# A change to a kernel

A Trainium2 kernel in raw Bass. Each change is traced through the code before it is run; then its result is given, and at the end why.

## The inputs

From the reference program:

~~~python
kernel_name = 'mk_prb_d2_jaxref_r8_d4ea92'
~~~

The reference program's inputs, by name, type and shape:

~~~text
L0_attn_hidden_states: float32 [1, 1024, 512]
L0_attn_up_w: float32 [128, 512]
L0_attn_gate_w: float32 [128, 512]
L0_attn_local_point: float32 [128]
L0_attn_local_approx_output: float32 [512, 128]
L0_attn_fuse_weight: float32 [512, 128, 6]
L0_attn_discount_factor: float32 [6]
L0_attn_ffn_gate_w: float32 [1248, 512]
L0_attn_ffn_up_w: float32 [1248, 512]
L0_attn_ffn_down_w: float32 [512, 1248]
L0_ffn_W_base: float32 [512, 512]
L0_ffn_b_base: float32 [512]
L0_ffn_W_router: float32 [8, 512]
L0_ffn_b_router: float32 [8]
L0_ffn_lora_A: float32 [8, 512, 16]
L0_ffn_lora_B: float32 [8, 16, 512]
L1_attn_W_in: float32 [2048, 512]
L1_attn_conv_w: float32 [1024, 4]
L1_attn_conv_b: float32 [1024]
L1_attn_W_x: float32 [64, 1024]
L1_attn_W_dt: float32 [1024, 32]
L1_attn_b_dt: float32 [1024]
L1_attn_A_log: float32 [1024, 16]
L1_attn_D: float32 [1024]
L1_attn_W_out: float32 [512, 1024]
L1_ffn_w: float32 [512, 512]
L1_ffn_b: float32 [512]
L1_ffn_lora_a: float32 [512, 16]
L1_ffn_lora_b: float32 [16, 512]
~~~

## The kernel

This version passes the check below. Parts that the changes do not touch are left out, as marked.

~~~python
from contextlib import ExitStack
import concourse.bass as bass
from concourse import mybir
F32 = mybir.dt.float32
ALU = mybir.AluOpType
ACT = mybir.ActivationFunctionType
AX_X = mybir.AxisListType.X
P = 128
T = 1024
TB = 256
NB = T // TB
TC = TB // P
H = 512
KH = H // P
F = 1280
NF = F // P
# ... lines 17 to 20 left out
DI = 1024
NJ = DI // P
NS = 16
NH = NS // 2
NK = 2 * NJ
KC = 4
RT = 32
RX = 16
LORA_SCALE = 2.0
A_LOG_MAX = 80.0
SP_OPS = 10
FLOOR = -40.0
CW = 1024
UPG, BASE, GU, WXP, F1, WO, WX = 0, 1, 3, 13, 14, 16, 20
NCHUNK = 24
RING = 4
C_LORA_A, C_LORA_B, C_LAO, C_FUSE = 0, 512, 1024, 1536
C_ROUTER = C_FUSE + G * H
# ... lines 39 to 41 left out
V_LP, V_B0, V_CW, V_CB, V_BDT, V_D, V_B1 = 0, 1, 5, 37, 45, 53, 61
V_DISC, V_BR = 65, 71
# ... lines 44 to 146 stand in the diff
        def bank(name, shape=(P, 2, TB)):
            return ctx.enter_context(nc.psum_tensor(name, list(shape), F32))
        def sem(name):
            return ctx.enter_context(nc.semaphore(name))
# ... lines 151 to 158 stand in the diff
        cm = sb("cm", [P, G])
# ... lines 160 to 162 left out
        x_sb = sb("x_sb", [P, KH, TB])
        xn0 = sb("xn0", [P, KH, TB])
        sq = sb("sq", [P, KH, TB])
# ... lines 166 to 169 left out
        q = sb("q", [P, G, TB])
        z8 = sb("z8", [P, TC, E])
        zs = sb("zs", [P, TC, E])
# ... lines 173 to 185 stand in the diff
        xb = sb("xb", [P, TB])
        ee = sb("ee", [P, TB])
        ww = sb("ww", [P, TB])
        gs = sb("gs", [P, TB])
        gg = sb("gg", [P, 3, TB])
        dt = sb("dt", [P, 2, TB])
        du = sb("du", [P, 2, TB])
        e0 = sb("e0", [P, 2, NS])
        c0 = sb("c0", [P, 2, NH])
        hprev = sb("hprev", [P, NJ, NS])
# ... lines 196 to 204 stand in the diff
        mean_w = cst[:, K_MEAN:K_MEAN + P]
        rms_w = cst[:, K_RMS:K_RMS + P]
        inv_k = cst[:, K_INV:K_INV + E]
        lora_a = resw[:, C_LORA_A:C_LORA_A + KH * P].rearrange("p (k m) -> p k m", k=KH)
        lora_b = resw[:, C_LORA_B:C_LORA_B + H]
        lao = resw[:, C_LAO:C_LAO + H]
        fuse = resw[:, C_FUSE:C_FUSE + G * H].rearrange("p (g m) -> p g m", g=G)
        router = resw[:, C_ROUTER:C_ROUTER + KH * E].rearrange("p (k m) -> p k m", k=KH)
        a_log = resw[:, C_ALOG:C_ALOG + NJ * NS]
# ... lines 214 to 224 stand in the diff
        s_gatew = [sem("s_gatew0"), sem("s_gatew1")]
        s_basew, s_f1w, s_wo = sem("s_basew"), sem("s_f1w"), sem("s_wo")
        s_x = sem("s_x")
        s_mean = [sem("s_mean0"), sem("s_mean1")]
        s_xc = [sem("s_xc0"), sem("s_xc1")]
# ... lines 230 to 236 left out
        s_gu, s_gcl, s_sig, s_silu, s_h, s_down = (sem("s_gu"), sem("s_gcl"), sem("s_sig"), sem("s_silu"),
                                                  sem("s_h"), sem("s_down"))
        s_acc0, s_x1, s_keepx = sem("s_acc0"), sem("s_x1"), sem("s_keepx")
        s_winx, s_xpad, s_conv, s_csig, s_u, s_halo = (sem("s_winx"), sem("s_xpad"), sem("s_conv"), sem("s_csig"),
                                                       sem("s_u"), sem("s_halo"))
        s_ssm, s_ssq, s_rms, s_rr, s_bct = sem("s_ssm"), sem("s_ssq"), sem("s_rms"), sem("s_rr"), sem("s_bct")
        s_bc, s_bce = sem("s_bc"), sem("s_bce")
# ... lines 244 to 255 stand in the diff
            def ring_used(kind, i, c):
                sem_, n = {UPG: (s_ud, c + 1), BASE: (s_basew, 2 * c + i + 1), GU: (s_gu, NF * c + i + 1),
# ... lines 258 to 267 stand in the diff
                    elif kind == "dg_a":
                        after(sp, s_dg, NJ * c + i - 1)
                        sp.dma_start(gate_sb[:, i % 2, :], gate_w[i]).then_inc(s_gatew[i % 2], 16)
                    else:
                        if len(ahead) >= RING:
                            ring_used(*ahead[-RING])
                        slot = first % RING
# ... lines 275 to 292 stand in the diff
            pe.wait_ge(s_res, 16 * NRESDMA)
            def chunk(n, more=0):
                at = n[0] + more
                pe.wait_ge(s_chunk[at % RING], 16 * (at // RING + 1) + 16 * (N1 // RING) * n[1])
                return ring[:, at % RING, :]
            def mm(out, w, x, start, stop):
                return nc.tensor.matmul(out, w, x, start=start, stop=stop, skip_group_check=True)
            def norm_sum(l, c, out, src):
# ... lines 301 to 303 left out
            def step(s, i, c, t):
                if s in ("mean0", "mean1"):
                    l = int(s[-1])
# ... lines 307 to 316 stand in the diff
                    pe.wait_ge(s_sq[l], c + 1)
                    norm_sum(l, c, small[:, 1, :], sq).then_inc(s_var[l], 1)
# ... lines 319 to 342 left out
                elif s == "gu":
                    if i == 0:
                        pe.wait_ge(s_uds, 3 * c + 3)
# ... lines 346 to 360 stand in the diff
                            for mt in range(KH):
                                m = mm(acc[mt // 2][:, mt % 2, :], w[:, k, mt * P:(mt + 1) * P],
# ... lines 363 to 386 left out
                elif s == "winx":
                    pe.wait_ge(s_xn[1], c + 1)
# ... lines 389 to 399 stand in the diff
                    w_x = chunk(t).rearrange("p (k m) -> p k m", k=NJ)
# ... lines 401 to 404 left out
                elif s == "rms":
# ... lines 406 to 453 stand in the diff
                            for mt in range(KH):
                                m = mm(acc[mt // 2][:, mt % 2, :], w[:, k, mt * P:(mt + 1) * P],
                                       xn1[:, 2 * kk + k, :], kk == 0 and k == 0 and mt % 2 == 0, False)
# ... lines 457 to 473 stand in the diff
            V.memset(hprev[:, :, :], 0.0).then_inc(s_setup_dve, 1)
            V.memset(dA[:, :, :, 0:1], 0.0).then_inc(s_setup_dve, 1)
            V.memset(ones8[:, :], 1.0).then_inc(s_setup_dve, 1)
            V.memset(xpad[:, :, 0:KC - 1], 0.0).then_inc(s_halo, 1)
            dve.wait_ge(s_res, 16 * NRESDMA)
# ... lines 479 to 482 left out
            V.tensor_scalar(negA[:, :, :], negA[:, :, :], -1.0, None, ALU.mult).then_inc(s_setup_dve, 1)
            def step(s, i, c, _n):
                if s in ("mean0", "mean1"):
                    l = int(s[-1])
# ... lines 487 to 492 stand in the diff
                                    ALU.subtract).then_inc(s_xc[l], 1)
                elif s in ("var0", "var1"):
# ... lines 495 to 499 left out
                elif s == "router":
                    dve.wait_ge(s_router, c + 1)
                    at = SP_OPS * c
# ... lines 503 to 525 left out
                elif s == "power":
# ... lines 527 to 533 left out
                    for n, g in enumerate(range(MIN_ORDER, G)):
                        dve.wait_ge(s_pow, 9 * c + 7)
                        V.scalar_tensor_tensor(q[:, g, :], q[:, g, :], cm[:, g:g + 1], keep[:, :], ALU.mult,
                                               ALU.mult).then_inc(s_pow, 1)
                elif s == "experts":
                    dve.wait_ge(s_wt, c + 1)
# ... lines 540 to 551 stand in the diff
                    for mt in range(KH):
                        V.scalar_tensor_tensor(x_sb[:, mt, :], acc[mt // 2][:, mt % 2, :], vec(V_B0 + mt),
                                               x_sb[:, mt, :], ALU.add, ALU.add).then_inc(s_x1, 1)
                elif s == "conv":
                    dve.wait_ge(s_xpad, 4 * c + i + 1)
                    after(dve, s_u, NJ * c + 2 * i - 2 if i > 1 else NJ * c)
                    for tap in range(KC + 1):
                        for d in range(2):
# ... lines 560 to 569 left out
                            else:
                                V.tensor_scalar(acc_, acc_, FLOOR, None, ALU.max).then_inc(s_conv, 1)
                    if i == 3:
                        V.tensor_copy(xpad[:, :, 0:KC - 1], xpad[:, :, TB:TB + KC - 1]).then_inc(s_halo, 1)
                elif s == "rms":
# ... lines 575 to 587 stand in the diff
                    V.tensor_scalar(ww[:, :], ee[:, :], 1.0, None, ALU.add).then_inc(s_w, 1)
# ... lines 589 to 591 left out
                elif s == "dg_c":
                    dve.wait_ge(s_ln, NJ * c + i + 1)
                    V.scalar_tensor_tensor(xb[:, :], xb[:, :], 0.0, ww[:, :], ALU.max, ALU.add).then_inc(s_m, 1)
                elif s == "mul":
                    j, hn = i // 2, i % 2
                    dve.wait_ge(s_du, NJ * c + j + 1)
                    dve.wait_ge(s_bce, NK * c + 8 * hn + 4)
                    after(dve, s_red, NK * c + i - 3 if i > 3 else NK * c)
                    V.tensor_tensor(bs[:, i % 4, :, :], Bb[:, hn * NH:hn * NH + NH, :],
                                    du[:, j % 2, :].unsqueeze(1).to_broadcast([P, NH, TB]),
                                    ALU.mult).then_inc(s_mul, 1)
                    dve.wait_ge(s_e0, NJ * c + j + 1)
                    after(dve, s_hprev, NK * c)
                    V.tensor_tensor(c0[:, i % 2, :], e0[:, j % 2, hn * NH:hn * NH + NH],
                                    hprev[:, j, hn * NH:hn * NH + NH], ALU.mult).then_inc(s_c0, 1)
                elif s == "add0":
                    dve.wait_ge(s_c0, NK * c + i + 1)
                    dve.wait_ge(s_mul, NK * c + i + 1)
                    V.tensor_tensor(bs[:, i % 4, :, 0:1], bs[:, i % 4, :, 0:1], c0[:, i % 2, :].unsqueeze(2),
                                    ALU.add).then_inc(s_add0, 1)
                elif s == "scan":
                    dve.wait_ge(s_exp, NK * c + i + 1)
                    dve.wait_ge(s_add0, NK * c + i + 1)
# ... lines 615 to 638 stand in the diff
            act.preload_act_table_set("natural_log_exp_and_others")
            act.wait_ge(s_res, 16 * NRESDMA)
            A(cm[:, :], disc, ACT.Exp, scale=-1.0).then_inc(s_setup_act, 1)
            act.wait_ge(s_setup_dve, 4)
            A(negA[:, :, :], negA[:, :, :], ACT.Exp).then_inc(s_setup_act, 1)
            def sigmoid(out, src, sem_, at):
                A(out, src, ACT.Exp, scale=-1.0).then_inc(sem_, 1)
                act.wait_ge(sem_, at + 1)
                A(out, out, ACT.Ln, bias=1.0).then_inc(sem_, 1)
                act.wait_ge(sem_, at + 2)
# ... lines 649 to 662 stand in the diff
                    act.wait_ge(s_var[l], c + 1)
                    A(rstd[:, :], small[:, 1, :], ACT.Ln, bias=cst[:, K_EPS:K_EPS + 1]).then_inc(s_rstd[l], 1)
                    act.wait_ge(s_rstd[l], 2 * c + 1)
                    A(rstd[:, :], rstd[:, :], ACT.Exp, scale=-0.5).then_inc(s_rstd[l], 1)
# ... lines 667 to 673 left out
                elif s == "power":
                    act.wait_ge(s_pow, 9 * c + 7)
                    for g in range(MIN_ORDER):
                        A(q[:, g, :], q[:, g, :], ACT.Copy, scale=cm[:, g:g + 1]).then_inc(s_tay, 1)
                elif s == "experts":
                    act.wait_ge(s_lora, c + 1)
# ... lines 680 to 690 stand in the diff
                        act.wait_ge(s_conv, 40 * c + 10 * i + 9 + d)
# ... lines 692 to 694 left out
                elif s == "wx":
                    act.wait_ge(s_ssm, c + 1)
                    A(ssm, small[:, 0, :], ACT.Copy).then_inc(s_ssq, 1)
                    A(sq[:, 0, :], small[:, 0, :], ACT.Square).then_inc(s_ssq, 1)
                elif s == "rms":
                    act.wait_ge(s_rms, c + 1)
                    A(rr, small[:, 1, :], ACT.Ln, bias=cst[:, K_EPS + 1:K_EPS + 2]).then_inc(s_rr, 1)
# ... lines 702 to 715 stand in the diff
                    A(ee[:, :], ee[:, :], ACT.Exp, scale=-1.0).then_inc(s_e, 1)
                elif s == "dg_b":
                    act.wait_ge(s_gcg, NJ * c + i + 1)
                    after(act, s_gg, NJ * c + i)
                    sigmoid(gs[:, :], gg[:, i % 3, :], s_gsig, 3 * (NJ * c + i))
# ... lines 721 to 726 stand in the diff
                    act.wait_ge(s_setup_dve, 6)
                    if hn == 0:
                        after(act, s_c0, NK * c + 2 * j - 2 if j > 1 else NK * c)
                        A(e0[:, j % 2, :], negA[:, j, :], ACT.Exp, scale=dt[:, j % 2, 0:1]).then_inc(s_e0, 1)
                    after(act, s_scan, NK * c + i - 1 if i > 1 else NK * c)
                    for n in range(NH):
                        m = A(dA[:, i % 2, n, 1:TB], dt[:, j % 2, 1:TB], ACT.Exp,
                              scale=negA[:, j, hn * NH + n:hn * NH + n + 1])
# ... lines 735 to 752 stand in the diff
                        TT(u[:, j, :], cv[:, j % 4, :], cs[:, d, :], ALU.mult).then_inc(s_u, 1)
                elif s == "dg_b":
                    pool.wait_ge(s_gsig, 3 * (NJ * c + i) + 3)
                    TT(gg[:, i % 3, :], gg[:, i % 3, :], gs[:, :], ALU.mult).then_inc(s_gg, 1)
                elif s == "dg_c":
                    pool.wait_ge(s_m, NJ * c + i + 1)
                    after(pool, s_exp, NK * c + 2 * i - 2 if i > 1 else NK * c)
                    TT(dt[:, i % 2, :], xb[:, :], ee[:, :], ALU.subtract).then_inc(s_dt, 1)
                    pool.wait_ge(s_dt, NJ * c + i + 1)
                    after(pool, s_mul, NK * c + 2 * i - 2 if i > 1 else NK * c)
                    TT(du[:, i % 2, :], dt[:, i % 2, :], u[:, i, :], ALU.mult).then_inc(s_du, 1)
                elif s == "cmul":
                    j, hn = i // 2, i % 2
                    pool.wait_ge(s_hprev, NK * c + i + 1)
# ... lines 767 to 773 stand in the diff
    import concourse.bacc as _bacc
# ... lines 775 to 777 left out
    def rows(w, k):
        return w.reshape(k, P, -1).transpose(1, 0, 2).reshape(P, -1)
# ... lines 780 to 786 left out
    down = wide(a[_L0A + "ffn_down_w"], F).T
    base, w1, wo = a[_L0F + "W_base"].T, a[_L1F + "w"].T, a[_L1A + "W_out"].T
    w_in = a[_L1A + "W_in"].T
    chunks = np.zeros((NCHUNK, P, CW), f32)
    chunks[UPG] = rows(np.concatenate([a[_L0A + "up_w"].T, a[_L0A + "gate_w"].T], 1), KH)
# ... lines 792 to 796 left out
    chunks[WXP] = rows(wide(a[_L1A + "W_x"].T, P), NJ)
    for i in range(4):
# ... lines 799 to 805 stand in the diff
    res[:, C_LAO:C_LAO + H] = a[_L0A + "local_approx_output"].T
    res[:, C_FUSE:C_FUSE + G * H] = a[_L0A + "fuse_weight"].transpose(1, 2, 0).reshape(P, G * H)
# ... lines 808 to 820 left out
    cst = np.zeros((P, NCONST), f32)
    cst[:, K_ID:K_ID + P] = np.eye(P)
    cst[:, K_MEAN:K_MEAN + P] = 1.0 / H
    for lo, n in ((0, RT), (RT, NS), (RT + NS, NS)):
        cst[lo:lo + n, K_RMS + lo:K_RMS + lo + n] = 1.0 / n
    cst[:, K_INV:K_INV + E] = 1.0 / np.arange(1, E + 1)
# ... lines 827 to 833 stand in the diff
    args = [nc.dram_tensor(k, w.shape, F32, kind="ExternalInput").ap() for k, w in arrays.items()]
    out = nc.dram_tensor("out_t", (P, KH, T), F32, kind="ExternalOutput").ap()
# ... lines 836 to 839 left out
~~~

## The check

Each version is built for the chip and then run in the instruction-level simulator with its race detector on. The run must end, and the outputs must be finite and agree with the reference within bounds. A version can fail by a data race, a semaphore race, a deadlock, NaN or inf, wrong values, a read of memory that it has not written, or a refusal by the build. The simulator fills memory that was never written with NaN and refuses most reads of bytes that still belong to an earlier tile.

## Change 1, to the kernel above

~~~diff
--- before.py
+++ after.py
@@ -44,103 +44,106 @@
 NRES = C_VEC + V_BR + E
 K_ID, K_MEAN, K_RMS, K_INV, K_EPS = 0, 128, 256, 384, 392
 NCONST = 394
-def scan_order():
+def scan_slots():
     slots = []
     for k in range(NK):
-        j, early, late = k // 2, [], []
-        early.append(("add0", k))
+        j = k // 2
+        early = [("add0", k), ("scan", k)]
         if k % 2 == 0 and j + 1 < NJ:
             early.append(("dg_a", j + 1))
+        if k:
+            early.append(("fold", k - 1))
+        early += [("save", k), ("cmul", k)]
         if k + 1 < NK:
             early += [("exp", k + 1), ("mul", k + 1)]
-        early += [("scan", k), ("cmul", k)]
+        late = []
         if k % 2 == 0 and j + 1 < NJ:
             late += [("dg_b", j + 1), ("dg_c", j + 1)]
+        if k % 2 and k < NK - 3 or k == NK - 4:
+            late += [("skip", jj) for jj in ([j] if k < NK - 4 else [NJ - 2, NJ - 1])]
         if k >= 2:
             late.append(("red", k - 2))
             if k % 2:
                 late.append(("fin", (k - 3) // 2))
         slots.append((early, late))
-    slots.append(([("red", NK - 2), ("red", NK - 1), ("fin", NJ - 1)], []))
     return slots
-def layer0_order():
-    out = [("mean0", 0, 4), ("var0", 0, 4), ("router", 0, 4), ("updelta", 0, 8), ("lora", 0, 4), ("power", 0, 0),
-           ("experts", 0, 2), ("gu", 0, 8), ("base", 0, 16), ("gu", 1, 8), ("hmul", 0, 0)]
+SCAN_END = [("fold", NK - 1), ("red", NK - 2), ("red", NK - 1), ("fin", NJ - 1)]
+OUT_STEPS = [("prev", "wout", i, 8, 0) for i in range(4)] + [("prev", "out", 0, 0, 0), ("prev", "store", 0, 0, 0)]
+FFN1_STEPS = [("", "ffn1a", 0, 4, 0), ("", "ffn1", 0, 20, 0), ("", "keepx", 0, 0, 0)]
+def layer0_steps():
+    out = [("xload", 0, 6), ("mean0", 0, 8), ("var0", 0, 8), ("router", 0, 4), ("updelta", 0, 8), ("lora", 0, 4),
+           ("power", 0, 0), ("gu", 0, 8), ("base", 0, 16), ("experts", 0, 2), ("gu", 1, 8), ("gu", 2, 8), ("hmul", 0, 0)]
     for f in range(NF):
-        out.append(("down", f, 4))
-        if f + 2 < NF:
-            out.append(("gu", f + 2, 8))
+        if f + 3 < NF:
+            out.append(("gu", f + 3, 8))
         if f + 1 < NF:
             out.append(("hmul", f + 1, 0))
-    out += [("taylor", 0, 28), ("loraout", 0, 4), ("x1", 0, 0)]
-    return out
-def phase_a(with_layer0):
-    slots, rest = scan_order(), layer0_order() if with_layer0 else []
-    total, done, out = sum(w for _, _, w in rest) or 1, 0, []
-    for k, (early, late) in enumerate(slots):
-        out += early
-        while rest and (done < total * (k + 1) / NK or k >= NK - 1):
-            s, i, w = rest.pop(0)
-            done += w
-            out.append(("next", s, i))
-        out += late
-    return out
-def pre_order():
-    out = []
+        out.append(("down", f, 4))
+    return [("next",) + s + (0,) for s in out + [("taylor", 0, 28), ("loraout", 0, 4), ("x1", 0, 0)]]
+def pre_steps():
+    out = [("mean1", 0, 6, NK - 4), ("var1", 0, 6, 0)]
     for c in range(4):
-        out.append(("winx", c))
+        out.append(("winx", c, 8, 0))
         if c:
-            out.append(("conv", c - 1))
+            out.append(("conv", c - 1, 0, 0))
         if c > 1:
-            out.append(("csilu", c - 2))
-    out += [("conv", 3), ("csilu", 2), ("csilu", 3), ("wx", 0), ("rms", 0), ("dg_a", 0)]
-    out += [("bc", i) for i in range(4)] + [("dg_b", 0), ("dg_c", 0)] + [("bc", i) for i in range(4, 8)]
-    out += [("keepx", 0)]
-    out += [("exp", 0), ("mul", 0)] + [("bc", i) for i in range(8, 16)]
-    return out
-PROLOGUE = ([("next", s, i) for s, i, _ in layer0_order()] + [("next", "mean1", 0), ("next", "var1", 0)]
-            + [("next",) + s for s in pre_order()])
-OUT_STEPS = [("ffn1a", 0), ("ffn1", 0), ("next", "mean1", 0), ("wout", 0), ("wout", 1), ("next", "var1", 0),
-             ("wout", 2), ("wout", 3), ("out", 0)]
-BODY = ([("next", "xload", 0)] + phase_a(True) + OUT_STEPS + [("next",) + s for s in pre_order()] + [("store", 0)])
-LAST = phase_a(False) + [s for s in OUT_STEPS if s[0] != "next"] + [("store", 0)]
+            out.append(("csilu", c - 2, 0, 0))
+    out += [("conv", 3, 0, 0), ("csilu", 2, 0, 0), ("csilu", 3, 4, 0), ("wx", 0, 8, 0), ("rms", 0, 4, 0)]
+    out += [("dg_a", 0, 2, NK - 1), ("bc", 0, 8, 0), ("dg_b", 0, 0, 0), ("bc", 1, 8, 0), ("dg_c", 0, 0, 0),
+            ("exp", 0, 0, 0), ("mul", 0, 0, 0), ("bc", 2, 8, 0), ("bc", 3, 8, 0)]
+    return [("next",) + s for s in out]
+def spread(steps):
+    total, done, out, rest = sum(s[3] for s in steps), 0, [], list(steps)
+    for k, (early, late) in enumerate(scan_slots()):
+        out += [("",) + s for s in early]
+        while rest and rest[0][4] <= k and (done < total * (k + 1) / NK or k == NK - 1):
+            w = rest.pop(0)
+            done += w[3]
+            out.append(w[:3])
+        out += [("",) + s for s in late]
+    assert not rest
+    return out + [("",) + s for s in SCAN_END]
+PROLOGUE = [s[:3] for s in layer0_steps()[1:] + pre_steps()]
+FIRST = spread(FFN1_STEPS + layer0_steps() + pre_steps())
+BODY = spread(OUT_STEPS + FFN1_STEPS + layer0_steps() + pre_steps())
+LAST = spread(OUT_STEPS + FFN1_STEPS) + [("",) + s[1:3] for s in OUT_STEPS]
+WHICH = {"next": 1, "": 0, "prev": -1}
 def streamed(order):
     out = []
-    for s in order:
-        nxt = s[0] == "next"
-        s, i = (s[1:] if nxt else s)[:2]
+    for which, s, i in order:
+        d = WHICH[which]
         if s in ("updelta", "wx"):
-            out.append(({"updelta": UPG, "wx": WXP}[s], 0, nxt))
+            out.append(({"updelta": UPG, "wx": WXP}[s], 0, d))
         elif s in ("base", "ffn1"):
-            out += [({"base": BASE, "ffn1": F1}[s], kk, nxt) for kk in range(2)]
+            out += [({"base": BASE, "ffn1": F1}[s], kk, d) for kk in range(2)]
         elif s in ("gu", "wout", "winx"):
-            out.append(({"gu": GU, "wout": WO, "winx": WX}[s], i, nxt))
+            out.append(({"gu": GU, "wout": WO, "winx": WX}[s], i, d))
         elif s in ("down", "dg_a"):
-            out.append((s, i, nxt))
+            out.append((s, i, d))
     return out
 def in_ring(order):
     return [c for c in streamed(order) if c[0] not in ("down", "dg_a")]
-def run(eng, step):
+def run(eng, stretch):
+    stretch(PROLOGUE, 0, -1, 0)
+    stretch(FIRST, N0, 0, 0)
+    with eng.Fori(1, NB - 1) as b:
+        stretch(BODY, N0 + N1, b, b - 1)
+    stretch(LAST, N0 + N1 + N2 * (NB - 2), NB - 1, 0)
+def stepper(step):
     def stretch(order, first, b, turns):
-        n = first
         for s in order:
-            nxt = s[0] == "next"
-            step(s[-2], s[-1], b + 1 if nxt else b, (n, turns))
-            n += len(in_ring([s]))
-    stretch(PROLOGUE, 0, -1, 0)
-    stretch(BODY, N0, 0, 0)
-    with eng.Fori(1, NB - 1) as b:
-        stretch(BODY, N0, b, b)
-    stretch(LAST, N0 + N1 * (NB - 1), NB - 1, 0)
-N0, N1 = len(in_ring(PROLOGUE)), len(in_ring(BODY))
-assert N1 % RING == 0
+            step(s[1], s[2], b + WHICH[s[0]], (first, turns))
+            first += len(in_ring([s]))
+    return stretch
+N0, N1, N2 = len(in_ring(PROLOGUE)), len(in_ring(FIRST)), len(in_ring(BODY))
+assert N2 % RING == 0 and in_ring(FIRST)[-RING:] == in_ring(BODY)[-RING:]
 def bc_rows(i):
     part, r = i // 4, 2 * (i % 4)
     return (part // 2) * NH + r, part % 2
 def after(eng, sem, n):
     if not isinstance(n, int) or n > 0:
         eng.wait_ge(sem, n)
-def build(nc, xT, chunks, down_w, gate_w, res, wdt, lb1, consts, outT):
+def build(nc, xT, chunks, down_w, gate_w, res, lb1, consts, outT):
     with ExitStack() as ctx:
         def sb(name, shape):
             return ctx.enter_context(nc.sbuf_tensor(name, shape, F32))
@@ -151,8 +154,7 @@
         ring = sb("ring", [P, RING, CW])
         resw = sb("resw", [P, NRES])
         down_sb = sb("down_sb", [P, 2, H])
-        gate_sb = sb("gate_sb", [P, 2, H])
-        wdt_sb = sb("wdt_sb", [RT, DI])
+        gate_sb = sb("gate_sb", [P, 2, H + P])
         lb1_sb = sb("lb1_sb", [RX, H])
         cst = sb("cst", [P, NCONST])
         negA = sb("negA", [P, NJ, NS])
@@ -173,13 +175,14 @@
         tau = sb("tau", [P, TC])
         wrep = sb("wrep", [P, TC, P])
         hw = sb("hw", [P, TB])
-        gcl = sb("gcl", [P, 2, TB])
-        sig = sb("sig", [P, 2, TB])
+        gcl = sb("gcl", [P, 3, TB])
+        sig = sb("sig", [P, 3, TB])
         h = sb("h", [P, 3, TB])
         xres = sb("xres", [P, KH, TB])
         xn1 = sb("xn1", [P, KH, TB])
         xpad = sb("xpad", [P, NJ, TB + KC - 1])
         u = sb("u", [P, NJ, TB])
+        z = sb("z", [P, NJ, TB])
         bct = sb("bct", [P, TB])
         Bb = sb("Bb", [P, NS, TB])
         Cb = sb("Cb", [P, NS, TB])
@@ -196,9 +199,9 @@
         dA = sb("dA", [P, 2, NH, TB])
         bs = sb("bs", [P, 4, NH, TB])
         fa = sb("fa", [P, TB])
-        ha = sb("ha", [RX, TB])
         cv, cs = q[:, 0:4, :], sig
         ssm, rr = h[:, 0, :], h[:, 1, :]
+        ha = hw[0:RX, :]
         def vec(i, rows=P):
             return resw[0:rows, C_VEC + i:C_VEC + i + 1]
         ident = cst[:, K_ID:K_ID + P]
@@ -214,11 +217,11 @@
         la1 = resw[:, C_LA1:C_LA1 + KH * RX].rearrange("p (k m) -> p k m", k=KH)
         disc = resw[:, C_VEC + V_DISC:C_VEC + V_DISC + G]
         b_router = resw[:, C_VEC + V_BR:C_VEC + V_BR + E]
-        pair = [bank("pair0"), bank("pair1")]
+        pair = [bank("pair0"), bank("pair1"), bank("pair2")]
         acc = [bank("acc0"), bank("acc1")]
         ybank = bank("ybank")
         small = bank("small")
-        side = [bank("side0"), bank("side1")]
+        side = bank("side")
         s_res, s_setup_act, s_setup_dve = sem("s_res"), sem("s_setup_act"), sem("s_setup_dve")
         s_chunk = [sem(f"s_chunk{i}") for i in range(RING)]
         s_downw = [sem("s_downw0"), sem("s_downw1")]
@@ -244,12 +247,12 @@
         s_dg, s_xb, s_gcg, s_e, s_w, s_ln, s_m = (sem("s_dg"), sem("s_xb"), sem("s_gcg"), sem("s_e"), sem("s_w"),
                                                   sem("s_ln"), sem("s_m"))
         s_dt, s_du, s_gsig, s_gg = sem("s_dt"), sem("s_du"), sem("s_gsig"), sem("s_gg")
-        s_e0, s_exp, s_c0, s_mul, s_add0, s_scan, s_hprev, s_cmul, s_red, s_fa, s_z = (
+        s_e0, s_exp, s_c0, s_mul, s_add0, s_scan, s_hprev, s_cmul, s_fold, s_skip, s_red, s_fa, s_z = (
             sem("s_e0"), sem("s_exp"), sem("s_c0"), sem("s_mul"), sem("s_add0"), sem("s_scan"), sem("s_hprev"),
-            sem("s_cmul"), sem("s_red"), sem("s_fa"), sem("s_z"))
-        s_ffn1a, s_ha, s_ffn1, s_acc1, s_out, s_store = (sem("s_ffn1a"), sem("s_ha"), sem("s_ffn1"), sem("s_acc1"),
-                                                         sem("s_out"), sem("s_store"))
-        NRESDMA = 4
+            sem("s_cmul"), sem("s_fold"), sem("s_skip"), sem("s_red"), sem("s_fa"), sem("s_z"))
+        s_ffn1a, s_ha, s_ffn1, s_out, s_store = (sem("s_ffn1a"), sem("s_ha"), sem("s_ffn1"), sem("s_out"),
+                                                 sem("s_store"))
+        NRESDMA = 3
         block = ctx.enter_context(nc.Block())
         @block.sync
         def _(sp):
@@ -258,10 +261,10 @@
                            WXP: (s_ssm, c + 1), F1: (s_f1w, 2 * c + i + 1), WO: (s_wo, 4 * c + i + 1),
                            WX: (s_winx, 4 * c + i + 1)}[kind]
                 sp.wait_ge(sem_, n)
-            def load(order, first, b, before):
+            def loads(order, first, b, before):
                 ahead = list(before)
-                for kind, i, nxt in streamed(order):
-                    c = b + 1 if nxt else b
+                for kind, i, d in streamed(order):
+                    c = b + d
                     if kind == "down":
                         after(sp, s_down, NF * c + i - 1)
                         sp.dma_start(down_sb[:, i % 2, :], down_w[i]).then_inc(s_downw[i % 2], 16)
@@ -275,18 +278,14 @@
                         sp.dma_start(ring[:, slot, :], chunks[kind + i]).then_inc(s_chunk[slot], 16)
                         ahead.append((kind, i, c))
                         first += 1
-            def tail(order, b):
-                return [(kind, i, b + 1 if nxt else b) for kind, i, nxt in in_ring(order)][-RING:]
+            def stretch(order, first, b, _turns):
+                before = {id(PROLOGUE): [], id(FIRST): PROLOGUE}.get(id(order), BODY)
+                loads(order, first, b, [(kind, i, b - 1 + d) for kind, i, d in in_ring(before)][-RING:])
             sp.dma_start(x_sb[:, :, :], xT[:, :, 0:TB]).then_inc(s_x, 16)
             sp.dma_start(cst[:, :], consts).then_inc(s_res, 16)
             sp.dma_start(resw[:, :], res).then_inc(s_res, 16)
-            sp.dma_start(wdt_sb[:, :], wdt).then_inc(s_res, 16)
             sp.dma_start(lb1_sb[:, :], lb1).then_inc(s_res, 16)
-            load(PROLOGUE, 0, -1, [])
-            load(BODY, N0, 0, tail(BODY, -1))
-            with sp.Fori(1, NB - 1) as b:
-                load(BODY, N0, b, tail(BODY, b - 1))
-            load(LAST, N0 + N1 * (NB - 1), NB - 1, tail(BODY, NB - 2))
+            run(sp, stretch)
             sp.wait_ge(s_store, 16 * NB)
         @block.tensor
         def _(pe):
@@ -307,10 +306,9 @@
                     src = x_sb
                     if l == 0:
                         pe.wait_ge(s_x, 16 * c + 16)
-                        after(pe, s_bct, c)
+                        after(pe, s_ha, c)
                     else:
                         pe.wait_ge(s_x1, KH * c + KH)
-                        after(pe, s_ha, c)
                     norm_sum(l, c, small[:, 0, :], src).then_inc(s_mean[l], 1)
                 elif s in ("var0", "var1"):
                     l = int(s[-1])
@@ -346,15 +344,15 @@
                     elif i == 1:
                         pe.wait_ge(s_hw, c + 1)
                     else:
-                        pe.wait_ge(s_h, NF * c + i - 1)
+                        after(pe, s_h, NF * c + i - 2 if i > 2 else NF * c)
                     w = chunk(t).rearrange("p (k m) -> p k m", k=KH)
                     for half in range(2):
                         for k in range(KH):
-                            m = mm(pair[i % 2][:, half, :], w[:, k, half * P:(half + 1) * P], xn0[:, k, :],
+                            m = mm(pair[i % 3][:, half, :], w[:, k, half * P:(half + 1) * P], xn0[:, k, :],
                                    k == 0, k == KH - 1)
                     m.then_inc(s_gu, 1)
                 elif s == "base":
-                    after(pe, s_out, KH * c - KH)
+                    after(pe, s_keepx, KH * c)
                     for kk in range(2):
                         w = chunk(t, kk).rearrange("p (k m) -> p k m", k=2)
                         for k in range(2):
@@ -389,11 +387,11 @@
                     if i >= 2:
                         pe.wait_ge(s_xpad, 4 * c + i - 1)
                     else:
-                        after(pe, s_gcg, NJ * c)
+                        pe.wait_ge(s_h, NF * c + NF)
                     w = chunk(t).rearrange("p (k m) -> p k m", k=KH)
                     for half in range(2):
                         for k in range(KH):
-                            m = mm(side[i % 2][:, half, :], w[:, k, half * P:(half + 1) * P], xn1[:, k, :],
+                            m = mm(pair[i % 2][:, half, :], w[:, k, half * P:(half + 1) * P], xn1[:, k, :],
                                    k == 0, k == KH - 1)
                     m.then_inc(s_winx, 1)
                 elif s == "wx":
@@ -406,48 +404,43 @@
                     pe.wait_ge(s_ssq, 2 * c + 2)
                     mm(small[:, 1, :], rms_w, sq[:, 0, :], True, True).then_inc(s_rms, 1)
                 elif s == "bc":
-                    if i < 2:
-                        pe.wait_ge(s_h, NF * c + NF)
-                        pe.wait_ge(s_bct, c + 1)
-                    else:
-                        pe.wait_ge(s_bce, NK * c + i - 1)
-                    for half in range(2):
-                        n, which = bc_rows(i)
-                        row = RT + NS * which + n + half
-                        m = mm(pair[i % 2][:, half, :], cst[:, K_ID + row:K_ID + row + 1].to_broadcast([P, P]),
-                               bct[:, :], True, True)
-                    m.then_inc(s_bc, 1)
+                    for r in range(4 * i, 4 * i + 4):
+                        if r < 2:
+                            pe.wait_ge(s_bct, c + 1)
+                            pe.wait_ge(s_xpad, 4 * c + 4)
+                        else:
+                            pe.wait_ge(s_bce, NK * c + r - 1)
+                        for half in range(2):
+                            n, which = bc_rows(r)
+                            row = RT + NS * which + n + half
+                            m = mm(pair[r % 2][:, half, :],
+                                   cst[:, K_ID + row:K_ID + row + 1].to_broadcast([P, P]), bct[:, :], True, True)
+                        m.then_inc(s_bc, 1)
                 elif s == "dg_a":
                     pe.wait_ge(s_bct, c + 1)
-                    if i < 2:
-                        pe.wait_ge(s_xpad, 4 * c + 4)
-                    else:
-                        pe.wait_ge(s_gcg, NJ * c + i - 1)
-                        pe.wait_ge(s_xb, NJ * c + i - 1)
-                    mm(side[i % 2][:, 0, :], wdt_sb[:, i * P:(i + 1) * P], bct[0:RT, :], True, True)
+                    after(pe, s_gcg, NJ * c + i)
+                    after(pe, s_xb, NJ * c + i)
                     pe.wait_ge(s_gatew[i % 2], 16 * (NJ // 2) * c + 16 * (i // 2 + 1))
+                    mm(side[:, 0, :], gate_sb[0:RT, i % 2, H:H + P], bct[0:RT, :], True, True)
                     for k in range(KH):
-                        m = mm(side[i % 2][:, 1, :], gate_sb[:, i % 2, k * P:(k + 1) * P], xn1[:, k, :],
+                        m = mm(side[:, 1, :], gate_sb[:, i % 2, k * P:(k + 1) * P], xn1[:, k, :],
                                k == 0, k == KH - 1)
                     m.then_inc(s_dg, 1)
                 elif s == "red":
                     j, hn = i // 2, i % 2
-                    pe.wait_ge(s_cmul, NK * c + i + 1)
+                    pe.wait_ge(s_fold, NK * c + i + 1)
                     if hn == 0:
                         after(pe, s_fa, NJ * c + j)
-                    for n in range(NH):
+                    for n in range(NH // 2):
                         m = mm(ybank[:, 0, :], ident, bs[:, i % 4, n, :], hn == 0 and n == 0,
-                               hn == 1 and n == NH - 1)
+                               hn == 1 and n == NH // 2 - 1)
                     m.then_inc(s_red, 1)
                 elif s == "ffn1a":
                     for k in range(KH):
                         m = mm(small[0:RX, 0, :], la1[:, k, :], xn1[:, k, :], k == 0, k == KH - 1)
                     m.then_inc(s_ffn1a, 1)
                 elif s == "ffn1":
-                    if isinstance(c, int) and c == NB - 1:
-                        pe.wait_ge(s_out, KH * c)
-                    else:
-                        pe.wait_ge(s_x1, KH * c + 2 * KH)
+                    after(pe, s_out, KH * c)
                     for kk in range(2):
                         w = chunk(t, kk).rearrange("p (k m) -> p k m", k=2)
                         for k in range(2):
@@ -457,17 +450,21 @@
                         m.then_inc(s_f1w, 1)
                     pe.wait_ge(s_ha, c + 1)
                     for mt in range(KH):
-                        m = mm(acc[mt // 2][:, mt % 2, :], lb1_sb[:, mt * P:(mt + 1) * P], ha[:, :], False, False)
+                        m = mm(acc[mt // 2][:, mt % 2, :], lb1_sb[:, mt * P:(mt + 1) * P], ha, False, True)
                     m.then_inc(s_ffn1, 1)
                 elif s == "wout":
+                    if isinstance(c, int) and c == NB - 1:
+                        pe.wait_ge(s_keepx, KH * c + KH)
+                    else:
+                        pe.wait_ge(s_x1, KH * c + 2 * KH)
                     pe.wait_ge(s_z, NJ * c + 2 * i + 2)
                     w = chunk(t).rearrange("p (k m) -> p k m", k=2)
                     for k in range(2):
                         for mt in range(KH):
-                            m = mm(acc[mt // 2][:, mt % 2, :], w[:, k, mt * P:(mt + 1) * P], u[:, 2 * i + k, :],
-                                   False, i == 3 and k == 1)
+                            m = mm(acc[mt // 2][:, mt % 2, :], w[:, k, mt * P:(mt + 1) * P], z[:, 2 * i + k, :],
+                                   i == 0 and k == 0 and mt % 2 == 0, i == 3 and k == 1)
                     m.then_inc(s_wo, 1)
-            run(pe, step)
+            run(pe, stepper(step))
         @block.vector
         def _(dve):
             V = nc.vector
@@ -487,6 +484,7 @@
                     xn = (xn0, xn1)[l]
                     dve.wait_ge(s_mean[l], c + 1)
                     if l == 1:
+                        after(dve, s_dg, NJ * c)
                         after(dve, s_ffn1, c)
                     V.tensor_tensor(xn[:, :, :], x_sb[:, :, :],
                                     small[:, 0, :].unsqueeze(1).to_broadcast([P, KH, TB]),
@@ -540,12 +538,12 @@
                     V.tensor_tensor(hw[:, :], pair[1][:, 1, :], hw[:, :], ALU.mult).then_inc(s_hw, 1)
                 elif s == "gu":
                     dve.wait_ge(s_gu, NF * c + i + 1)
-                    after(dve, s_h, NF * c + i - 1 if i > 1 else NF * c)
-                    V.tensor_scalar(gcl[:, i % 2, :], pair[i % 2][:, 0, :], FLOOR, None, ALU.max).then_inc(s_gcl, 1)
+                    after(dve, s_h, NF * c + i - 2 if i > 2 else NF * c)
+                    V.tensor_scalar(gcl[:, i % 3, :], pair[i % 3][:, 0, :], FLOOR, None, ALU.max).then_inc(s_gcl, 1)
                 elif s == "hmul":
                     dve.wait_ge(s_silu, NF * c + i + 1)
                     after(dve, s_down, NF * c + i - 2 if i > 2 else NF * c)
-                    V.tensor_tensor(h[:, i % 3, :], gcl[:, i % 2, :], pair[i % 2][:, 1, :],
+                    V.tensor_tensor(h[:, i % 3, :], gcl[:, i % 3, :], pair[i % 3][:, 1, :],
                                     ALU.mult).then_inc(s_h, 1)
                 elif s == "x1":
                     dve.wait_ge(s_acc0, c + 1)
@@ -575,13 +573,16 @@
                     dve.wait_ge(s_rr, 2 * c + 2)
                     V.tensor_tensor(bct[:, :], ssm, rr, ALU.mult).then_inc(s_bct, 1)
                 elif s == "keepx":
-                    after(dve, s_store, 16 * c)
-                    V.tensor_copy(xres[:, :, :], x_sb[:, :, :]).then_inc(s_keepx, 1)
+                    dve.wait_ge(s_ffn1, c + 1)
+                    after(dve, s_out, KH * c)
+                    for mt in range(KH):
+                        V.scalar_tensor_tensor(xres[:, mt, :], acc[mt // 2][:, mt % 2, :], vec(V_B1 + mt),
+                                               x_sb[:, mt, :], ALU.add, ALU.add).then_inc(s_keepx, 1)
                 elif s == "dg_a":
                     dve.wait_ge(s_dg, NJ * c + i + 1)
                     dve.wait_ge(s_xb, NJ * c + i + 1)
                     after(dve, s_z, NJ * c + i - 2 if i > 2 else NJ * c)
-                    V.tensor_scalar(gg[:, i % 3, :], side[i % 2][:, 1, :], FLOOR, None, ALU.max).then_inc(s_gcg, 1)
+                    V.tensor_scalar(gg[:, i % 3, :], side[:, 1, :], FLOOR, None, ALU.max).then_inc(s_gcg, 1)
                 elif s == "dg_b":
                     dve.wait_ge(s_e, 2 * NJ * c + 2 * i + 2)
                     after(dve, s_m, NJ * c + i)
@@ -615,24 +616,30 @@
                     flat = bs[:, i % 4, :, :].rearrange("p n t -> p (n t)")
                     V.tensor_tensor_scan(flat, dA[:, i % 2, :, :].rearrange("p n t -> p (n t)"), flat, 0.0, ALU.mult,
                                          ALU.add).then_inc(s_scan, 1)
+                elif s == "save":
                     dve.wait_ge(s_scan, NK * c + i + 1)
                     V.tensor_copy(hprev[:, i // 2, (i % 2) * NH:(i % 2) * NH + NH].unsqueeze(2),
                                   bs[:, i % 4, :, TB - 1:TB]).then_inc(s_hprev, 1)
+                elif s == "fold":
+                    dve.wait_ge(s_cmul, NK * c + i + 1)
+                    half = NH // 2
+                    V.tensor_tensor(bs[:, i % 4, 0:half, :], bs[:, i % 4, 0:half, :], bs[:, i % 4, half:, :],
+                                    ALU.add).then_inc(s_fold, 1)
                 elif s == "fin":
                     dve.wait_ge(s_red, NK * c + 2 * i + 2)
                     after(dve, s_z, NJ * c + i)
-                    V.scalar_tensor_tensor(fa[:, :], u[:, i, :], vec(V_D + i), ybank[:, 0, :], ALU.mult,
-                                           ALU.add).then_inc(s_fa, 1)
+                    dve.wait_ge(s_skip, NJ * c + i + 1)
+                    V.tensor_tensor(fa[:, :], z[:, i, :], ybank[:, 0, :], ALU.add).then_inc(s_fa, 1)
                     dve.wait_ge(s_fa, NJ * c + i + 1)
                     dve.wait_ge(s_gg, NJ * c + i + 1)
-                    V.tensor_tensor(u[:, i, :], fa[:, :], gg[:, i % 3, :], ALU.mult).then_inc(s_z, 1)
+                    V.tensor_tensor(z[:, i, :], fa[:, :], gg[:, i % 3, :], ALU.mult).then_inc(s_z, 1)
                 elif s == "out":
                     dve.wait_ge(s_wo, 4 * c + 4)
-                    dve.wait_ge(s_keepx, c + 1)
+                    dve.wait_ge(s_keepx, KH * c + KH)
                     for mt in range(KH):
-                        V.scalar_tensor_tensor(xres[:, mt, :], acc[mt // 2][:, mt % 2, :], vec(V_B1 + mt),
-                                               xres[:, mt, :], ALU.add, ALU.add).then_inc(s_out, 1)
-            run(dve, step)
+                        V.tensor_tensor(sq[:, mt, :], acc[mt // 2][:, mt % 2, :], xres[:, mt, :],
+                                        ALU.add).then_inc(s_out, 1)
+            run(dve, stepper(step))
         @block.scalar
         def _(act):
             A = nc.scalar.activation
@@ -649,14 +656,16 @@
                 A(out, out, ACT.Exp, scale=-1.0).then_inc(sem_, 1)
             def step(s, i, c, _n):
                 if s == "xload":
-                    act.wait_ge(s_keepx, c)
+                    act.wait_ge(s_keepx, KH * c)
                     act.dma_start(x_sb[:, :, :], xT[:, :, bass.ds(c * TB, TB)]).then_inc(s_x, 16)
                 elif s == "store":
                     act.wait_ge(s_out, KH * c + KH)
-                    act.dma_start(outT[:, :, bass.ds(c * TB, TB)], xres[:, :, :]).then_inc(s_store, 16)
+                    act.dma_start(outT[:, :, bass.ds(c * TB, TB)], sq[:, :, :]).then_inc(s_store, 16)
                 elif s in ("mean0", "mean1"):
                     l = int(s[-1])
                     act.wait_ge(s_xc[l], c + 1)
+                    if l == 0:
+                        after(act, s_store, 16 * c - 16)
                     A(sq[:, :, :], (xn0, xn1)[l][:, :, :], ACT.Square).then_inc(s_sq[l], 1)
                 elif s in ("var0", "var1"):
                     l = int(s[-1])
@@ -680,11 +689,11 @@
                     A(hw[:, :], pair[1][:, 0, :], ACT.Copy).then_inc(s_wt, 1)
                 elif s == "gu":
                     act.wait_ge(s_gcl, NF * c + i + 1)
-                    sigmoid(sig[:, i % 2, :], gcl[:, i % 2, :], s_sig, 3 * (NF * c + i))
+                    sigmoid(sig[:, i % 3, :], gcl[:, i % 3, :], s_sig, 3 * (NF * c + i))
                 elif s == "winx":
                     act.wait_ge(s_winx, 4 * c + i + 1)
                     act.wait_ge(s_halo, c + 1)
-                    A(xpad[:, 2 * i:2 * i + 2, KC - 1:], side[i % 2][:, :, :], ACT.Copy).then_inc(s_xpad, 1)
+                    A(xpad[:, 2 * i:2 * i + 2, KC - 1:], pair[i % 2][:, :, :], ACT.Copy).then_inc(s_xpad, 1)
                 elif s == "csilu":
                     for d in range(2):
                         j = 2 * i + d
@@ -702,14 +711,15 @@
                     act.wait_ge(s_rr, 2 * c + 1)
                     A(rr, rr, ACT.Exp, scale=-0.5).then_inc(s_rr, 1)
                 elif s == "bc":
-                    n, which = bc_rows(i)
-                    act.wait_ge(s_bc, NK * c + i + 1)
-                    after(act, s_cmul if which else s_mul, NK * c)
-                    A((Cb if which else Bb)[:, n:n + 2, :], pair[i % 2][:, :, :], ACT.Copy).then_inc(s_bce, 1)
+                    for r in range(4 * i, 4 * i + 4):
+                        n, which = bc_rows(r)
+                        act.wait_ge(s_bc, NK * c + r + 1)
+                        after(act, s_cmul if which else s_mul, NK * c - 1 + i // 2)
+                        A((Cb if which else Bb)[:, n:n + 2, :], pair[r % 2][:, :, :], ACT.Copy).then_inc(s_bce, 1)
                 elif s == "dg_a":
                     act.wait_ge(s_dg, NJ * c + i + 1)
                     after(act, s_dt, NJ * c + i)
-                    A(xb[:, :], side[i % 2][:, 0, :], ACT.Identity, bias=vec(V_BDT + i)).then_inc(s_xb, 1)
+                    A(xb[:, :], side[:, 0, :], ACT.Identity, bias=vec(V_BDT + i)).then_inc(s_xb, 1)
                     act.wait_ge(s_xb, NJ * c + i + 1)
                     A(ee[:, :], xb[:, :], ACT.Abs).then_inc(s_e, 1)
                     act.wait_ge(s_e, 2 * NJ * c + 2 * i + 1)
@@ -721,6 +731,9 @@
                 elif s == "dg_c":
                     act.wait_ge(s_w, 2 * NJ * c + 2 * i + 2)
                     A(ww[:, :], ww[:, :], ACT.Ln).then_inc(s_ln, 1)
+                elif s == "skip":
+                    after(act, s_wo, 4 * c)
+                    A(z[:, i, :], u[:, i, :], ACT.Copy, scale=vec(V_D + i)).then_inc(s_skip, 1)
                 elif s == "exp":
                     j, hn = i // 2, i % 2
                     act.wait_ge(s_dt, NJ * c + j + 1)
@@ -735,18 +748,18 @@
                     m.then_inc(s_exp, 1)
                 elif s == "ffn1a":
                     act.wait_ge(s_ffn1a, c + 1)
-                    A(ha[:, :], small[0:RX, 0, :], ACT.Copy, scale=LORA_SCALE).then_inc(s_ha, 1)
-            run(act, step)
+                    A(ha, small[0:RX, 0, :], ACT.Copy, scale=LORA_SCALE).then_inc(s_ha, 1)
+            run(act, stepper(step))
         @block.gpsimd
         def _(pool):
             TT = nc.gpsimd.tensor_tensor
             def step(s, i, c, _n):
                 if s == "gu":
                     pool.wait_ge(s_sig, 3 * (NF * c + i) + 3)
-                    TT(gcl[:, i % 2, :], gcl[:, i % 2, :], sig[:, i % 2, :], ALU.mult).then_inc(s_silu, 1)
+                    TT(gcl[:, i % 3, :], gcl[:, i % 3, :], sig[:, i % 3, :], ALU.mult).then_inc(s_silu, 1)
                 elif s == "csilu":
-                    after(pool, s_z, NJ * c)
-                    after(pool, s_wo, 4 * c)
+                    after(pool, s_skip, NJ * c)
+                    after(pool, s_du, NJ * c)
                     for d in range(2):
                         j = 2 * i + d
                         pool.wait_ge(s_csig, 3 * (NJ * c + j) + 3)
@@ -767,7 +780,7 @@
                     pool.wait_ge(s_bce, NK * c + 8 * hn + 8)
                     TT(bs[:, i % 4, :, :], bs[:, i % 4, :, :], Cb[:, hn * NH:hn * NH + NH, :],
                        ALU.mult).then_inc(s_cmul, 1)
-            run(pool, step)
+            run(pool, stepper(step))
 _L0A, _L0F, _L1A, _L1F = "L0_attn_", "L0_ffn_", "L1_attn_", "L1_ffn_"
 def kernel(**inputs):
     import numpy as np
@@ -799,7 +812,10 @@
         chunks[WO + i] = rows(wo[2 * P * i:2 * P * (i + 1)], 2)
         chunks[WX + i] = rows(w_in[:, 2 * P * i:2 * P * (i + 1)], KH)
     down_w = down.reshape(NF, P, H)
-    gate_w = np.stack([rows(w_in[:, DI + P * j:DI + P * (j + 1)], KH) for j in range(NJ)])
+    gate_w = np.zeros((NJ, P, H + P), f32)
+    for j in range(NJ):
+        gate_w[j, :, :H] = rows(w_in[:, DI + P * j:DI + P * (j + 1)], KH)
+        gate_w[j, :RT, H:] = a[_L1A + "W_dt"][P * j:P * (j + 1)].T
     res = np.zeros((P, NRES), f32)
     res[:, C_LORA_A:C_LORA_A + KH * P] = rows(a[_L0F + "lora_A"].transpose(1, 0, 2).reshape(H, P), KH)
     res[:, C_LORA_B:C_LORA_B + H] = a[_L0F + "lora_B"].reshape(P, H)
@@ -827,7 +843,7 @@
     cst[:, K_EPS], cst[:, K_EPS + 1] = 1e-5, 1e-6
     arrays = {
         "x_t": rows(a[_L0A + "hidden_states"][0].T, KH).reshape(P, KH, T), "chunks": chunks, "down_w": down_w,
-        "gate_w": gate_w, "res": res, "wdt": a[_L1A + "W_dt"].T, "lb1": a[_L1F + "lora_b"], "consts": cst,
+        "gate_w": gate_w, "res": res, "lb1": a[_L1F + "lora_b"], "consts": cst,
     }
     arrays = {k: np.ascontiguousarray(w) for k, w in arrays.items()}
     nc = _bacc.Bacc("TRN2", target_bir_lowering=False, num_devices=1)
~~~

### Trace

1. The diff, hunk by hunk.
- Ordering functions: `scan_slots` adds "fold", "save" and "skip". `spread` mixes OUT, FFN1, layer 0 and pre steps into 16 slots. PROLOGUE, FIRST, BODY and LAST are rebuilt; N1 becomes the length of FIRST, N2 that of BODY.
- `run`/`stepper`: the loop passes `turns` = b - 1.
- SBUF: wdt_sb and ha go, gate_sb is widened by P columns, gcl and sig get 3 slots, z is new, ha becomes a view of hw.
- PSUM: pair has 3 banks, side has 1.
- Semaphores: s_fold and s_skip added, s_acc1 removed, NRESDMA 4 to 3.
- SP: `loads` and `stretch` replace `load` and `tail`.
- PE: waits in mean, gu, base, winx, bc, dg_a, red, ffn1, wout.
- DVE: mean1, gu, hmul, keepx, dg_a, save, fold, fin, out.
- ACT: xload, store, mean0, gu, winx, bc, dg_a, skip, ffn1a.
- Pool: gu and csilu waits.
- Host: W_dt is packed into gate_w, the wdt argument is dropped.

2. PSUM space. Each `bank` is 2*256*4 = 2048 bytes, one bank. Three pair, two acc, ybank, small and side make 8, which is what the Trainium skill's PSUM page gives per partition. It fits exactly.

3. SBUF space. The z buffer adds 8192 bytes, gate_sb 1024, gcl and sig 1024 each; wdt_sb frees 4096 and ha 1024. Net growth is 6144 bytes. Taking G = 6 and E = 8, the printed buffers come to about 208036 bytes, against roughly 212992 usable. The buffers on lines 160-162 and 166-169 are left out, so the total cannot be formed. This remains a modest build risk.

4. Weights and slots. FIRST weighs FFN1 24 + layer 0 208 + pre 94 = 326, so 20.375 a slot. Layer 0 ends at 232, below slot 11's limit of 244.5, and mean1 is held until slot 12. In slot 12 come mean1, var1, winx 0, winx 1, conv 0, winx 2. Slot 13 takes conv 1 to csilu 3 and wx (288). Slot 14 takes rms, after which `("dg_a", 0, 2, NK - 1)` holds the rest until slot 15.

5. Does csilu overwrite u too early, or block Pool? It waits `after(pool, s_skip, NJ * c)` and `after(pool, s_du, NJ * c)`. The skips for j = 6, 7 and dg_c 7 are in the late part of slot 12; csilu 0 is in slot 13. Both targets are therefore issued first.

6. Does the next block's bc overwrite Bb or Cb in use? For i = 0, 1 the wait is NK*c - 1, covering k = 14, the last user of half 0; for i = 2, 3 it is NK*c, covering k = 15. mul 14, mul 15, cmul 14 and cmul 15 are all issued by the early part of slot 15. `after(act, s_cmul if which else s_mul, NK * c - 1 + i // 2)` closes it.

7. pair with three banks: gu 3 waits s_h >= NF*c + 1, so h 0 has left pair[0]; gu 9 waits NF*c + 7, so h 6 has left it. winx waits for all NF h values, and bc waits for xpad 4*c + 4. Those bank reuses are ordered. The PE lines of "experts" are left out.

8. xn1: the next mean1 writes it while dg_a reads it. The added `after(dve, s_dg, NJ * c)` asks for all eight dg of the current block; dg_a 7 is early in slot 12, ahead of mean1 there. It can be met.

9. DVE order in slot 15 of FIRST (b = 0). Early: add0 15, scan 15, fold 14, save 15. Then the rest list: ("next", "dg_a", 0), later dg_b, dg_c, mul 0. Only then the late part, red 13 and fin (15 - 3)//2 = 6. SCAN_END follows, with fin 7.

10. What does the next dg_a 0 wait for on DVE? The unchanged line is `after(dve, s_z, NJ * c + i - 2 if i > 2 else NJ * c)`. With i = 0 and c = 0 + 1 it is s_z >= 8.

11. Who raises s_z? Only fin, on this same DVE queue. Finished so far: k = 3 gives fin 0, 5 gives 1, 7 gives 2, 9 gives 3, 11 gives 4, 13 gives 5. So s_z is 6. fin 6 and fin 7 are issued after the waiting dg_a. Could another engine or a later increment lift it? No other printed line increments s_z, and the DVE stream is in order with the wait ahead of its own producers. In the old order the pre steps followed all of phase_a, fin 7 included, so the same wait was met.

12. Does the PROLOGUE hit this? There c = 0, `after` sees 0 and skips it. The stop is thus at the end of FIRST, on every schedule. DVE never reaches tensor_scalar into gg[:, 0, :], s_gcg stays at 8, and ACT, PE and Pool starve behind it.

13. Ring counts. FIRST holds 2 + 1 + 10 + 2 + 4 + 1 = 20 chunks, BODY 24, and the assert on the last four holds. But `chunk` still has `16 * (N1 // RING) * n[1]`, now 5 per turn where BODY makes 6. On turn 1 (b = 2) PE's wait is 16 too low, so it can read a ring slot before its DMA lands. That is a second fault, a possible data race, but only in the loop's second trip.

14. Remaining places. gate_sb[0:RT] is read after the s_gatew wait, which moved above that matmul. side is shared, but DVE waits s_xb before reading it and PE waits for both readers. fold halves the n dimension before red, and red sums 4 of 8. fin reads z after s_skip. skip waits s_wo, and in BODY wout 3 is in slot 1 ahead of skip 0. These close.

15. Weighing: the wait of step 10 precedes its only producers on one in-order queue, and is reached in FIRST before the loop. The ring fault lies later, and space is unproven. The forecast is a hang, with DVE stuck at s_z >= 8 while it stands at 6.

Verdict before the run: it deadlocks (chance of passing: 3 in 100).

### Result

The version deadlocked.

~~~text
DeadlockException: Deadlock detected!
simulate(): machine quiescent with 42 timeline(s) still parked — deadlock:
  core 0 I-1285: parked on SemWait { wait: SyncWait { sync_type: semaphore, id: 157, ant_name: Some("s_bce"), wait_mode: sem_ge_imm, wait_value: Some(21), wait_reg: None }, receive_overhead_ns: 29 }
  core 0 I-216: parked on SemWait { wait: SyncWait { sync_type: semaphore, id: 113, ant_name: Some("s_wo"), wait_mode: sem_ge_reg, wait_value: None, wait_reg: Some("SP_tmp_213") }, receive_overhead_ns: 0 }
  core 0 I-3192: parked on SemWait { wait: SyncWait { sync_type: semaphore, id: 181, ant_name: Some("s_z"), wait_mode: sem_ge_imm, wait_value: Some(8), wait_reg: None }, receive_overhead_ns: 7 }
[cut]
~~~

## Trying a fix

Steps 10 and 11 found it: `s_z` parked at 8 is DVE's `dg_a` 0. Mended alike: `mul` 0 awaits `s_red` 16 ahead of `fold` 15; LAST's `skip` 0 awaits a later `wout` 3; LAST's `out` rewrites `sq` under a store; step 13's `N1`.

~~~diff
--- before.py
+++ after.py
@@ -66,4 +66,6 @@
             if k % 2:
                 late.append(("fin", (k - 3) // 2))
+        if k == NK - 1:
+            early, late = early + late, []
         slots.append((early, late))
     return slots
@@ -293,5 +295,5 @@
             def chunk(n, more=0):
                 at = n[0] + more
-                pe.wait_ge(s_chunk[at % RING], 16 * (at // RING + 1) + 16 * (N1 // RING) * n[1])
+                pe.wait_ge(s_chunk[at % RING], 16 * (at // RING + 1) + 16 * (N2 // RING) * n[1])
                 return ring[:, at % RING, :]
             def mm(out, w, x, start, stop):
@@ -582,5 +584,5 @@
                     dve.wait_ge(s_dg, NJ * c + i + 1)
                     dve.wait_ge(s_xb, NJ * c + i + 1)
-                    after(dve, s_z, NJ * c + i - 2 if i > 2 else NJ * c)
+                    after(dve, s_z, NJ * c + i - 2 if i > 2 else NJ * c - int(i == 0))
                     V.tensor_scalar(gg[:, i % 3, :], side[:, 1, :], FLOOR, None, ALU.max).then_inc(s_gcg, 1)
                 elif s == "dg_b":
@@ -598,5 +600,5 @@
                     dve.wait_ge(s_du, NJ * c + j + 1)
                     dve.wait_ge(s_bce, NK * c + 8 * hn + 4)
-                    after(dve, s_red, NK * c + i - 3 if i > 3 else NK * c)
+                    after(dve, s_red, NK * c + i - 3)
                     V.tensor_tensor(bs[:, i % 4, :, :], Bb[:, hn * NH:hn * NH + NH, :],
                                     du[:, j % 2, :].unsqueeze(1).to_broadcast([P, NH, TB]),
@@ -637,4 +639,5 @@
                     dve.wait_ge(s_wo, 4 * c + 4)
                     dve.wait_ge(s_keepx, KH * c + KH)
+                    after(dve, s_store, 16 * c)
                     for mt in range(KH):
                         V.tensor_tensor(sq[:, mt, :], acc[mt // 2][:, mt % 2, :], xres[:, mt, :],
@@ -733,5 +736,5 @@
                     A(ww[:, :], ww[:, :], ACT.Ln).then_inc(s_ln, 1)
                 elif s == "skip":
-                    after(act, s_wo, 4 * c)
+                    after(act, s_wo, 4 * c - 3 + i // 2)
                     A(z[:, i, :], u[:, i, :], ACT.Copy, scale=vec(V_D + i)).then_inc(s_skip, 1)
                 elif s == "exp":
~~~

`fin` 6 now precedes the next `dg_a` 0, whose wait of `NJ * c - 1` covers `gg` slot 0's last reader. `mul` 0 waits for `red` 12, the last reader of `bs` slot 0; `skip` waits only for the `wout` that read its `z` row. `out` awaits the earlier store, and `N2` counts 6 loads a turn. No memory is added. The left-out PE waits remain a risk, yet every printed wait now has an earlier producer. Chance of passing: 80 in 100.

The patched version passed the check.

The patch cures the fault and passed the check; it was not run on a chip. On PE and DVE, `red` 13 and `fin` 6 now stand ahead of the next block's `dg_a` 0. No hunk was tested alone. "counts 6 loads a turn" holds per ring slot, for a turn loads 24 chunks. "waits only for the `wout` that read its `z` row" also takes in the earlier ones.

## Why change 1 failed

The deciding rule is the code's order plus the Trainium skill's PSUM page: VectorE and ScalarE queues are strict FIFO, so a wait whose remaining producers stand behind it on its own queue is never met. In the kernel before the change all of `phase_a`, fin 7 included, preceded the pre steps, which protected the same line.

Lowering the target alone would not have been enough: with fin 6 still behind, slot 0 of `gg` held j = 6, which `fin` 6 had not yet read.

For `skip` the rule is the same through a second engine: its producer stood behind work on PE that needed ACT. For `sq`, a store that is still reading has to finish before the buffer is written again; the old `keepx` waited on `s_store` before it wrote `xres`. For the ring, the count added per turn has to be that of the stretch that repeats.

A chip would hang too.

The trace in hindsight. The forecast was right, by the real cause: steps 9 to 11. Their 6 against 8 recounts correctly, as do the ring counts 20 and 24.

Step 14 is false: "These close". It checked `skip` only in BODY. In LAST the total is 56, 3.5 a slot, so wout 3 falls in slot 6. skip 0 in slot 1 waits for it on ACT, so DVE stops at dg_a 2 on `s_xb`, ahead of fold 1, and PE stops at red 1 in slot 3: a later deadlock (not run), cured by asking `4 * c - 3 + i // 2` instead. The trace also missed `mul` 0, and LAST's `out` writing `sq` without waiting for the earlier store.

Step 13's second fault is real by the code, though no run showed it alone; the patched version uses `N2`.

Step 3's total took G = 6 and E = 8, which the printed offsets bear out (71 - 65 and 392 - 384), but lacked the buffers that are not printed; the simulation ran, so the build's space doubt is settled. The patched version adds no buffer.

To carry over. When a software pipeline moves the next block's steps ahead of the current block's tail, check each affected wait in every stretch built (FIRST, BODY and LAST): no increment that it still lacks may stand behind it on its own in-order queue, or on another queue behind work that itself depends on something after the wait. Before accepting a lower target, check that the buffer slot is really free.
